# A change to a kernel

A Trainium2 kernel in raw Bass. Each change is traced through the code before it is run; then its result is given, and at the end why.

## The inputs

From the reference program:

~~~python
kernel_name = 'mk_flamingo_gated_d1_seqx_r4_c39f7c'
~~~

The reference program's inputs, by name, type and shape:

~~~text
x: float32 [16, 112, 256]
ctx_1024: float32 [16, 375, 256]
g_xattn: float32 [1]
g_ffn: float32 [1]
L0_xattn_Wq: float32 [256, 1024]
L0_xattn_Wkv: float32 [256, 2048]
L0_xattn_Wo: float32 [1024, 256]
L0_xattn_ln1_w: float32 [256]
L0_xattn_ln1_b: float32 [256]
L0_xattn_ln2_w: float32 [256]
L0_xattn_ln2_b: float32 [256]
L0_ffn_gate_w: float32 [4, 256]
L0_ffn_eg: float32 [4, 688, 256]
L0_ffn_eu: float32 [4, 688, 256]
L0_ffn_ed: float32 [4, 256, 688]
L0_ffn_sg: float32 [688, 256]
L0_ffn_su: float32 [688, 256]
L0_ffn_sd: float32 [256, 688]
~~~

## The kernel

This version passes the check below. Parts that the changes do not touch are left out, as marked.

~~~python
from contextlib import ExitStack
import concourse.bass as bass
from concourse import mybir
ALU = mybir.AluOpType
ACT = mybir.ActivationFunctionType
AX = mybir.AxisListType
F32 = mybir.dt.float32
F32R = mybir.dt.float32r
EPS = 1e-5
P = 128
DH = 64
KT = 4
CT = 3
PAIRS = 8
GB = 4
def flamingo_block(nc, x, ctx_in, g_xattn, g_ffn, Wq, Wkv, Wo, ln_wb,
                   gate_wT, gateT, upT, downT, out):
    B, L, D = x.shape
    S = ctx_in.shape[1]
    INNER = Wq.shape[1]
    E1, _, I = gateT.shape
    E = E1 - 1
    C = D // P
    SK = S + L
    KW = (SK + KT - 1) // KT * KT
    KR = KW // KT
    SR = S // CT
    H = INNER // DH
    assert H == 2 * PAIRS and S % CT == 0 and KW - SK == 1 and C == 2
    N = B * L
    GT = GB * L
    G = B // GB
    MS = [116] * 4 + [112] * 2
# ... lines 34 to 38 left out
    SPLIT = lambda t: t.bitcast(F32)
    with ExitStack() as life:
        def sem(name):
            return life.enter_context(nc.semaphore(name))
        def sb(stack, name, shape, dt=F32):
            return stack.enter_context(nc.sbuf_tensor(name, shape, dt))
# ... lines 45 to 49 left out
        neghalf = sb(life, "neghalf", [P, CT])
# ... lines 51 to 57 left out
        one = ExitStack()
        wkv_h = sb(one, "wkv_h", [P, C, 2 * INNER], F32R)
        wkv_l = sb(one, "wkv_l", [P, C, 2 * INNER], F32R)
        wq = sb(one, "wq", [P, C, INNER])
        lnw = sb(one, "lnw", [P, 4, C])
        ctx_raw = sb(one, "ctx_raw", [SR, CT, D])
        rows = sb(one, "rows", [SR, CT + 1, D])
        st = sb(one, "st", [SR, CT + 1, 6])
        mv = sb(one, "mv", [SR, CT + 1, 2])
        ve = sb(one, "ve", [SR, CT + 1])
        rstd = sb(one, "rstd", [SR, CT + 1])
        lst = sb(one, "lst", [L, 6])
        lmv = sb(one, "lmv", [L, 2])
        lve = sb(one, "lve", [L, 1])
        lrstd = sb(one, "lrstd", [L, 1])
        val = sb(one, "val", [P, C, KW])
# ... lines 74 to 84 stand in the diff
        rsum = sb(one, "rsum", [L, H])
        rinv = sb(one, "rinv", [L, H])
        prob = sb(one, "prob", [L, 4, KW])
        probT = sb(one, "probT", [KR, 4, KT, L])
        o_h = sb(one, "o_h", [P, PAIRS, L], F32R)
        o_l = sb(one, "o_l", [P, PAIRS, L], F32R)
        one.close()
# ... lines 92 to 118 left out
        bank = [life.enter_context(nc.psum_tensor(f"bank{i}", [P, 512], F32)) for i in range(8)]
        bS = bank[0:2]
        bT = bank[2:4]
        bK, bV, bO, bM = bank[4:8]
        gb, ub, yb = bank[0:2], bank[4:6], [bank[6], bank[2]]
        rb = [bank[3], bank[7]]
        x_in, ctx_loaded, small_in, wq_in, out_done = map(sem, (
            "x_in", "ctx_loaded", "small_in", "wq_in", "out_done"))
        wk_in, wv_in, wo_in = map(sem, ("wk_in", "wv_in", "wo_in"))
# ... lines 128 to 143 stand in the diff
            "fstats", "faggr", "fve_done", "frstd_done", "frow_done", "ft_done", "xnT_done"))
        xn_hi_done, xn_lo_done, gated = map(sem, ("xn_hi_done", "xn_lo_done", "gated"))
        route, route_exp, comb_t, comb_c, comb_out = map(sem, (
            "route", "route_exp", "comb_t", "comb_c", "comb_out"))
        cb_in = [sem(f"cb_in{i}") for i in range(2)]
        ffw_in, ffw_hi, ffw_lo, gw_in = map(sem, ("ffw_in", "ffw_hi", "ffw_lo", "gw_in"))
        gate_mm, up_mm, silu_done, h_mul, h_hi_done, h_lo_done, down_mm, y_out, acc_done = map(sem, (
            "gate_mm", "up_mm", "silu_done", "h_mul", "h_hi_done", "h_lo_done", "down_mm", "y_out",
            "acc_done"))
# ... lines 153 to 159 stand in the diff
        W0 = 1
        F0 = 1
        H0 = 2
        D0 = 1
        Y0 = 1
        A0 = 1
        ROUTED = 12
        def piece(g):
            return (P, bass.ds(g * I, I)), (MS[0], bass.ds(g * D + GUW, D))
        LAST = ((MS[4], slice(GUW + 4 * D, FW)),)
# ... lines 170 to 183 stand in the diff
            load_ctx(0)
            sp.dma_start(x1[:, :, :], x.rearrange("b l d -> l b d")).then_inc(x_in, 16)
            sp.dma_start(lnw[:, :, :], ln_wb).then_inc(small_in, 16)
            sp.dma_start(gates[:, 0:1], g_xattn.rearrange("(a n) -> a n", a=1).broadcast_to((P, 1))
                         ).then_inc(small_in, 16)
            sp.dma_start(gates[:, 1:2], g_ffn.rearrange("(a n) -> a n", a=1).broadcast_to((P, 1))
                         ).then_inc(small_in, 16)
            for c in range(C):
                sp.dma_start(raw[:, c * INNER:(c + 1) * INNER],
                             Wkv[c * P:(c + 1) * P, 0:INNER]).then_inc(wk_in, 16)
            sp.dma_start(wq[:, :, :], Wq.rearrange("(c p) n -> p c n", p=P)).then_inc(wq_in, 16)
            for c in range(C):
                sp.dma_start(raw[:, (C + c) * INNER:(C + c + 1) * INNER],
                             Wkv[c * P:(c + 1) * P, INNER:2 * INNER]).then_inc(wv_in, 16)
            load_ctx(1)
            sp.wait_ge(wk_lo, C)
            sp.dma_start(raw[:, 0:PAIRS * D].rearrange("p (j d) -> p j d", j=PAIRS),
                         Wo.rearrange("(j p) d -> p j d", p=P)).then_inc(wo_in, 16)
            with sp.Fori(2, B) as t:
                load_ctx(t)
            def load_expert(k):
                gate = gateT[k, :, :].rearrange("(c p) i -> p c i", p=P)
                up = upT[k, :, :].rearrange("(c p) i -> p c i", p=P)
                for n, w in enumerate((gate, up)):
                    sp.dma_start(raw[:, n * C * I:(n + 1) * C * I].rearrange("p (c i) -> p c i", c=C),
                                 w).then_inc(ffw_in, 16)
                for m0, m1 in ((0, 4), (4, M6)):
                    sp.dma_start(
# ... lines 212 to 214 left out
            def load_comb(k):
                sp.dma_start(cb[k % 2][:, :],
                             comb_dram[(k - 1) * B:k * B, :].rearrange("b l -> (b l)")
                             .partition_broadcast(P)).then_inc(cb_in[k % 2], 16)
            sp.wait_ge(wv_lo, C)
            sp.wait_ge(wo_lo, 1)
            load_expert(0)
            sp.wait_ge(x1_done, X0 + B)
            sp.dma_start(gw[:, :, :], gate_wT.rearrange("(c p) e -> p c e", p=P)
                         ).then_inc(gw_in, 16)
            sp.wait_ge(ffw_lo, PIECES)
            load_expert(1)
            sp.wait_ge(comb_c, 1)
            sp.dma_start(comb_dram, combT[:, :]).then_inc(comb_out, 16)
            sp.wait_ge(comb_out, 16)
            sp.wait_ge(xn_lo_done, G)
            load_comb(1)
            load_comb(2)
            for k in range(2, E1):
                sp.wait_ge(ffw_lo, PIECES * k)
                load_expert(k)
                if k >= 3:
                    sp.wait_ge(y_out, Y0 + C * G * (k - 1))
                    load_comb(k)
            QB = B // 4
            for q in range(4):
                sp.wait_ge(fin, QB * (q + 1))
                sp.dma_start(out[q * QB:(q + 1) * QB, :, :].rearrange("b l d -> l b d"),
                             x1[:, q * QB:(q + 1) * QB, :]).then_inc(out_done, 16)
            sp.wait_ge(out_done, 64)
        @block.tensor
        def _(pe):
            def three(out_ap, w_hi, w_lo, m_hi, m_lo, start, stop):
                pe.matmul(out_ap, w_hi, m_hi, start=start, stop=False)
                pe.matmul(out_ap, w_hi, m_lo, start=False, stop=False)
                return pe.matmul(out_ap, w_lo, m_hi, start=False, stop=stop)
            def turn_rows(t, c, bank_free):
                pe.wait_ge(rows_done, t + 1)
                for s, at_least in bank_free:
                    pe.wait_ge(s, at_least)
                for r in range(CT + 1):
                    n = SR if r < CT else L
                    mm = pe.transpose(bM[:, r * SR:r * SR + n], rows[0:n, r, c * P:(c + 1) * P],
                                      ident[0:n, 0:n])
                mm.then_inc(kvt_done, 1)
            def project_q(t, half, bank_free):
                pe.wait_ge(xq_done, t + 1)
                for s, at_least in bank_free:
                    pe.wait_ge(s, at_least)
                for i in range(4):
                    j = 4 * half + i
                    for c in range(C):
                        mm = pe.matmul(bM[:, i * L:(i + 1) * L], wq[:, c, j * P:(j + 1) * P],
                                       xq[:, c, :], start=(c == 0), stop=(c == C - 1))
                mm.then_inc(qproj, 1)
            def project_k(t, j):
                if j == 0:
# ... lines 272 to 281 stand in the diff
            def project_v(t, i, half):
                last = (i, half) == (PAIRS // 2 - 1, 1)
# ... lines 284 to 290 stand in the diff
                        s = 2 * half + n
                        cols = slice(INNER + 2 * P * i, INNER + 2 * P * (i + 1))
                        keys = slice(s * KR, (s + 1) * KR)
                        mm = three(to[0:KR, n * 2 * P:(n + 1) * 2 * P], kv_h[:, c, keys],
                                   kv_l[:, c, keys], wkv_h[:, c, cols], wkv_l[:, c, cols],
                                   c == 0, c == C - 1)
# ... lines 297 to 320 stand in the diff
                    pe.wait_ge(o_lo_done, O0 + 2 * b + j // 4)
                for s in range(KT):
                    for u in range(2):
                        mm = pe.matmul(bO[DH * u:DH * (u + 1), (j % 4) * L:(j % 4 + 1) * L],
                                       v[:, s, P * j + DH * u:P * j + DH * (u + 1)],
                                       probT[:, (2 * j + u) % 4, s, :],
                                       start=(s == 0), stop=(s == KT - 1))
                mm.then_inc(pv_done, 1)
            def project_out(b, bank_free):
                pe.wait_ge(o_lo_done, O0 + 2 * b + 2)
                for s, at_least in bank_free:
                    pe.wait_ge(s, at_least)
                for j in range(PAIRS):
# ... lines 334 to 341 stand in the diff
                mm.then_inc(ft_done, 1)
            def batch(b, before, next1, next2):
                for j in range(PAIRS):
                    if j > 0:
                        scores(b, j)
                        turn(b, j - 1)
                    if next1:
                        project_k(b + 1, j)
                        if j >= 2:
# ... lines 351 to 367 stand in the diff
                    project_v(b + 1, 3, 1)
# ... lines 369 to 375 stand in the diff
            pe.wait_ge(wq_in, 16)
            project_q(0, 0, [(val_done, 2)])
            pe.wait_ge(wk_lo, C)
# ... lines 379 to 389 stand in the diff
            for i in range(PAIRS // 2):
                project_v(0, i, 0)
                project_v(0, i, 1)
            pe.wait_ge(wo_lo, 1)
            batch(0, False, True, True)
            with pe.Fori(1, B - 2) as b:
                batch(b, True, True, True)
            batch(B - 2, True, True, False)
            batch(B - 1, True, False, False)
            def hidden(k, wt, g, m):
                n = (k * G + g) * M6 + m
                pe.wait_ge(h_mul, n + 1)
                if m == 0:
                    pe.wait_ge(ffw_lo, PIECES * k + PIECES - 1)
                    if isinstance(k, int):
                        pe.wait_ge(xn_lo_done, g + 1)
                for part, to, done in ((0, gb, gate_mm), (1, ub, up_mm)):
                    for c in range(C):
                        cols = slice((C * part + c) * I + MO[m], (C * part + c) * I + MO[m] + MS[m])
                        tok = bass.ds(g * GT, GT)
                        mm = three(to[m % 2][0:MS[m], 0:GT], w_h[wt][:, cols], w_l[wt][:, cols],
                                   xn_h[:, c, tok], xn_l[:, c, tok], c == 0, c == C - 1)
                    mm.then_inc(done, 1)
            def down(k, wt, g, m):
# ... lines 414 to 419 left out
                for c in range(C):
                    cols = slice(GUW + m * D + c * P, GUW + m * D + (c + 1) * P)
                    mm = three(yb[c][:, 0:GT], w_h[wt][0:MS[m], cols], w_l[wt][0:MS[m], cols],
                               h_h[0:MS[m], m, :], h_l[0:MS[m], m, :], m == 0, m == M6 - 1)
                mm.then_inc(down_mm, 1)
            def group(k, wt, g):
                for m in range(M6):
                    hidden(k, wt, g, m)
                    if 1 <= m < M6 - 2:
                        down(k, wt, g, m - 1)
                for m in range(M6 - 3, M6):
                    down(k, wt, g, m)
            def expert(k, wt):
                with pe.Fori(0, G) as g:
# ... lines 434 to 440 stand in the diff
                for c in range(C):
                    mm = pe.matmul(bank[3][0:L, b * E:(b + 1) * E], xnT[:, c, b * L:(b + 1) * L],
                                   gw[:, c, :], start=(c == 0), stop=(c == C - 1))
            mm.then_inc(gated, 1)
            with pe.Fori(G // 2, G) as g:
                group(0, 0, g)
            pe.wait_ge(route, ROUTED)
            pe.transpose(bM[0:E * B, 0:L], comb[:, :, :].rearrange("l e b -> l (e b)"),
# ... lines 449 to 452 left out
            for b in range(B):
# ... lines 454 to 457 left out
                for c in range(C):
                    mm = pe.transpose(rb[u][0:L, c * P:(c + 1) * P],
                                      accT[:, c, b * L:(b + 1) * L], ident[:, :])
                mm.then_inc(yt_done, 1)
        @block.scalar
        def _(act):
            def split_w(dst, src, loaded, at_least, done):
                act.wait_ge(loaded, at_least)
                act.activation(dst, src, ACT.Copy).then_inc(done, 1)
            def values_in(t, c):
                act.wait_ge(kvt_done, 2 * t + c + 1)
                if not (isinstance(t, int) and t == 0):
                    act.wait_ge(kv_hi_done, t)
                    act.wait_ge(kv_lo_done, t)
                    act.wait_ge(xq_done, t)
                act.activation(val[:, c, 0:S], bM[:, 0:S], ACT.Identity,
                               bias=lnw[:, 1, c:c + 1], scale=lnw[:, 0, c:c + 1])
                act.activation(val[:, c, S:SK], bM[:, S:SK], ACT.Identity,
                               bias=lnw[:, 3, c:c + 1], scale=lnw[:, 2, c:c + 1]
# ... lines 477 to 483 stand in the diff
                    act.wait_ge(pv_done, V0 + PAIRS * (t - 1) + 2 * i + 2)
                src = bK if (i, half) == (PAIRS // 2 - 1, 1) else bV
                act.activation(v[:, 2 * half:2 * half + 2, 2 * P * i:2 * P * (i + 1)],
                               src[0:KR, :].rearrange("p (s n) -> p s n", s=2), ACT.Copy
# ... lines 488 to 498 stand in the diff
                    act.activation(prob[:, h % 4, 0:SK], bS[u][0:L, 0:SK], ACT.Exp,
                                   bias=nmax[:, h:h + 1], accum_out=rsum[:, h:h + 1]
                                   ).then_inc(exped, 1)
            def heads_hi(b, half):
                act.wait_ge(pv_done, V0 + PAIRS * b + 4 * half + 4)
                act.wait_ge(wo_done, W0 + b)
                act.activation(o_h[:, 4 * half:4 * half + 4, :],
                               bO[:, 0:4 * L].rearrange("p (j l) -> p j l", j=4), ACT.Copy
                               ).then_inc(o_hi_done, 1)
            def residual_out(b):
                act.wait_ge(ft_done, F0 + b + 1)
                act.activation(xnT[:, :, bass.ds(b * L, L)],
                               bM[:, 0:C * L].rearrange("p (c l) -> p c l", c=C), ACT.Copy
                               ).then_inc(xnT_done, 1)
            def weights_hi(wt, parts):
                for n, cols in parts:
                    i = act.activation(w_h[wt][0:n, cols], raw[0:n, cols], ACT.Copy)
                i.then_inc(ffw_hi, 1)
# ... lines 517 to 524 stand in the diff
                            act.wait_ge(ffw_in, 64)
                            act.wait_ge(vproj, PAIRS * B)
                            act.wait_ge(qproj, 2 * B)
                        weights_hi(0, piece(j - 1) if j < PIECES else LAST)
                    if next1:
                        keys_hi(b + 1, j)
                        if j >= 2:
                            values_out(b + 1, (j - 2) // 2, j % 2)
                        if j == 4:
                            queries_hi(b + 1, 0)
                    if j == 4:
                        heads_hi(b, 0)
                    if next2 and j >= 5 and j < 7:
# ... lines 538 to 543 stand in the diff
                    values_out(b + 1, 3, 1)
                    exps(b + 1, 0)
            act.wait_ge(small_in, 48)
            act.wait_ge(const_set, 4)
            act.activation(tgate[:, :], gates[:, :], ACT.Tanh).then_inc(tanh_done, 1)
            for c in range(C):
                split_w(wkv_h[:, c, 0:INNER], raw[:, c * INNER:(c + 1) * INNER],
# ... lines 551 to 553 left out
            for c in range(C):
                split_w(wkv_h[:, c, INNER:2 * INNER], raw[:, (C + c) * INNER:(C + c + 1) * INNER],
                        wv_in, 16 * C, wv_hi)
            queries_hi(0, 0)
            for j in range(PAIRS):
# ... lines 559 to 561 left out
                if j == 1:
                    exps(0, 0)
# ... lines 564 to 577 left out
            def group(k, wt, g):
# ... lines 579 to 588 left out
                if k == 0:
                    act.wait_ge(down_mm, D0 + (k * G + g + 1) * M6)
                    for c in range(C):
                        act.activation(accT[:, c, bass.ds(g * GT, GT)], yb[c][:, 0:GT],
                                       ACT.Copy).then_inc(y_out, 1)
# ... lines 594 to 605 left out
            act.wait_ge(x1_done, X0 + B)
# ... lines 607 to 611 left out
            act.activation(ex[:, :, :], lg[:, :, :], ACT.Exp).then_inc(route_exp, 1)
            for g in range(G // 2 + 1, G):
                group(0, 0, g)
            weights_hi(1, LAST)
            expert(1, 1)
            expert(2, 0)
            expert(3, 1)
# ... lines 619 to 630 stand in the diff
                for n, r in TILES:
                    i = dve.bn_aggr(mv[0:n, r, :], st[0:n, r, :])
                i.then_inc(aggr, 1)
                dve.wait_ge(aggr, t + 1)
# ... lines 635 to 650 stand in the diff
                plain(dve)
                dve.bn_aggr(lmv[:, :], lst[:, :]).then_inc(laggr, 1)
                dve.wait_ge(laggr, t + 1)
                dve.tensor_scalar(lve[:, :], lmv[:, 1:2], EPS, None, ALU.add
                                  ).then_inc(lvar_eps, 1)
            def latent_norm(t):
                dve.wait_ge(lrstd_done, t + 1)
                dve.tensor_scalar(rows[0:L, CT, :], rows[0:L, CT, :], lmv[:, 0:1], lrstd[:, 0:1],
                                  ALU.subtract, ALU.mult).then_inc(rows_done, 1)
            def split_lo(dst, full, hi, waits, done):
                for s, at_least in waits:
                    dve.wait_ge(s, at_least)
                dve.tensor_tensor(dst, full, SPLIT(hi), ALU.subtract).then_inc(done, 1)
            def values_in_hi(t):
                dve.wait_ge(val_done, 2 * t + 2)
                if not (isinstance(t, int) and t == 0):
# ... lines 667 to 681 stand in the diff
                    dve.wait_ge(scored, H * b + h + 1)
                    dve.tensor_reduce(nmax[:, h:h + 1], bS[u][0:L, 0:SK], AX.X, ALU.max,
                                      negate=True).then_inc(maxed, 1)
# ... lines 685 to 696 stand in the diff
                         o_h[:, js, :], [(o_hi_done, 2 * b + half + 1)], o_lo_done)
            def rows_of(b):
                return x1[:, bass.ds(b, 1), :].rearrange("p a d -> p (a d)")
            def residual(b):
                dve.wait_ge(wo_done, W0 + b + 1)
                dve.scalar_tensor_tensor(rows_of(b), bM[0:L, 0:D], tgate[0:L, 0:1], rows_of(b),
                                         ALU.mult, ALU.add).then_inc(x1_done, 1)
            def residual_stats(b):
                dve.wait_ge(x1_done, X0 + b + 1)
# ... lines 706 to 712 left out
            def residual_norm(b):
                dve.wait_ge(frstd_done, b + 1)
                dve.wait_ge(ft_done, F0 + b)
                dve.tensor_scalar(frow[:, :], rows_of(b), fmv[:, 0:1], frstd[:, 0:1],
                                  ALU.subtract, ALU.mult).then_inc(frow_done, 1)
            def tokens_hi(g):
                tok = slice(g * GT, (g + 1) * GT)
                dve.tensor_copy(xn_h[:, :, tok], xnT[:, :, tok]).then_inc(xn_hi_done, 1)
            def batch(b, before, next1, next2):
# ... lines 722 to 729 stand in the diff
                        keys_lo(b + 1, j)
                        if j == 4:
                            queries_lo(b + 1, 0)
                    if j == 4:
                        heads_lo(b, 0)
                    if before and j == 0:
                        residual_stats(b - 1)
# ... lines 737 to 752 stand in the diff
                    dve.wait_ge(xnT_done, GB)
                    tokens_hi(0)
                if next2:
                    values_in_hi(b + 2)
                if next1:
                    maxima(b + 1, 0)
                    invert(b + 1, 0)
                    invert(b + 1, 1)
# ... lines 761 to 767 stand in the diff
                         wkv_h[:, c, 0:INNER], [(wk_hi, c + 1)], wk_lo)
            values_in_hi(0)
            queries_lo(0, 0)
            for j in range(PAIRS):
                keys_lo(0, j)
                if j == 0:
                    queries_lo(0, 1)
                    row_stats(1)
                if j == 1:
# ... lines 777 to 783 stand in the diff
            batch(0, False, True, True)
            with dve.Fori(1, B - 2) as b:
                batch(b, True, True, True)
            batch(B - 2, True, True, False)
            batch(B - 1, True, False, False)
            residual_stats(B - 1)
            dve.wait_ge(xnT_done, (G - 1) * GB)
# ... lines 791 to 806 left out
            def route_step(n):
# ... lines 808 to 812 left out
                if n == 1:
                    i = dve.tensor_tensor(lg[:, :, :], scores, over_e(lmax[:, :]), ALU.subtract)
# ... lines 815 to 819 left out
                if n == 4:
                    i = dve.tensor_tensor(sc[:, :, :], ex[:, :, :], over_e(wsum[:, :]), ALU.mult)
# ... lines 822 to 827 left out
                if n == 7:
                    i = dve.scalar_tensor_tensor(wsel[:, :, :], rank[:, :, :], 1.5, sc[:, :, :],
                                                 ALU.is_lt, ALU.mult)
# ... lines 831 to 836 left out
                if n == 11:
                    i = dve.tensor_tensor(comb[:, :, :].rearrange("p e b -> p b e"),
                                          wsel[:, :, :], over_e(wsum[:, :]), ALU.mult)
                i.then_inc(route, 1)
            def group(k, wt, g, steps=()):
                for m in range(M6):
# ... lines 843 to 846 left out
                    dve.tensor_tensor(hf[0:MS[m], m % 2, :], ub[m % 2][0:MS[m], 0:GT],
                                      sl[0:MS[m], m % 2, :], ALU.mult).then_inc(h_mul, 1)
# ... lines 849 to 852 left out
                    split_lo(h_l[0:MS[m], m, :], hf[0:MS[m], m % 2, :], h_h[0:MS[m], m, :],
# ... lines 854 to 856 left out
            def weighted(k, wt, g):
                dve.wait_ge(down_mm, D0 + (k * G + g + 1) * M6)
                dve.wait_ge(acc_done, A0 + C * ((k - 1) * G + g))
                for c in range(C):
                    dve.tensor_tensor(ytmp[:, c, :], yb[c][:, 0:GT],
                                      cb[wt][:, bass.ds(g * GT, GT)], ALU.mult
# ... lines 863 to 871 left out
            dve.wait_ge(xnT_done, B)
# ... lines 873 to 876 left out
            dve.tensor_copy(combT[:, :], bM[0:E * B, 0:L]).then_inc(comb_c, 1)
# ... lines 878 to 880 left out
            with dve.Fori(0, B // 2) as i:
                for u in range(2):
                    b = 2 * i + u
                    dve.wait_ge(yt_done, b + 1)
                    dve.scalar_tensor_tensor(rows_of(b), rb[u][0:L, 0:D], tgate[0:L, 1:2],
                                             rows_of(b), ALU.mult, ALU.add).then_inc(fin, 1)
        @block.gpsimd
        def _(pool):
            pool.memset(ident[:, :], 0.0).then_inc(ident0, 1)
            pool.memset(neghalf[:, :], -0.5).then_inc(const_set, 1)
            pool.memset(val[:, :, SK:KW], 0.0).then_inc(const_set, 1)
            pool.memset(prob[:, :, SK:KW], 0.0).then_inc(const_set, 1)
            pool.wait_ge(ident0, 1)
# ... lines 894 to 900 stand in the diff
                pool.sem_inc(s, start)
            pool.wait_ge(const_set, 4)
            def power(dst, src, cols):
                return pool.tensor_tensor(dst, src, cols, ALU.pow)
            def row_rstd(t):
                pool.wait_ge(var_eps, t + 1)
                power(rstd[:, 0:CT], ve[:, 0:CT], neghalf[0:SR, 0:CT])
                power(rstd[0:L, CT:CT + 1], ve[0:L, CT:CT + 1], neghalf[0:L, 0:1]
                      ).then_inc(rstd_done, 1)
# ... lines 910 to 912 left out
            def normalise(b, j):
                for u in range(2):
                    h = 2 * j + u
                    pool.wait_ge(inverted, H * b + h + 1)
                    plain(pool)
                    pool.tensor_scalar(prob[:, h % 4, 0:SK], prob[:, h % 4, 0:SK],
                                       rinv[:, h:h + 1], 1.0, ALU.mult, ALU.mult
                                       ).then_inc(normed, 1)
            def queries_in(t):
                pool.wait_ge(val_done, 2 * t + 2)
                if not (isinstance(t, int) and t == 0):
# ... lines 924 to 926 left out
            def values_in_lo(t):
                pool.wait_ge(kv_hi_done, t + 1)
                pool.tensor_tensor(kv_l[:, :, :], val[:, :, :], SPLIT(kv_h[:, :, :]),
                                   ALU.subtract).then_inc(kv_lo_done, 1)
# ... lines 931 to 933 left out
            def weights_lo(wt, count, parts):
                pool.wait_ge(ffw_hi, count)
                for n, cols in parts:
                    i = pool.tensor_tensor(w_l[wt][0:n, cols], raw[0:n, cols],
                                           SPLIT(w_h[wt][0:n, cols]), ALU.subtract)
                i.then_inc(ffw_lo, 1)
            def tokens_lo(g):
                tok = slice(g * GT, (g + 1) * GT)
                pool.wait_ge(xn_hi_done, g + 1)
                pool.tensor_tensor(xn_l[:, :, tok], xnT[:, :, tok], SPLIT(xn_h[:, :, tok]),
                                   ALU.subtract).then_inc(xn_lo_done, 1)
            def batch(b, before, next1, next2):
                for j in range(PAIRS):
                    if before and j == 1:
# ... lines 948 to 950 left out
                    if not next1 and 1 <= j <= PIECES:
# ... lines 952 to 959 left out
                if next1:
# ... lines 961 to 965 left out
            for c in range(C):
                pool.wait_ge(wv_hi, c + 1)
                pool.tensor_tensor(wkv_l[:, c, INNER:2 * INNER],
                                   raw[:, (C + c) * INNER:(C + c + 1) * INNER],
                                   SPLIT(wkv_h[:, c, INNER:2 * INNER]), ALU.subtract
# ... lines 971 to 977 left out
            pool.tensor_tensor(wo_l[:, :, :], raw[:, 0:PAIRS * D].rearrange("p (j d) -> p j d", j=PAIRS),
                               SPLIT(wo_h[:, :, :]), ALU.subtract).then_inc(wo_lo, 1)
# ... lines 980 to 1015 left out
        both = np.concatenate([np.asarray(shared)[None], np.asarray(routed)])
# ... lines 1017 to 1037 left out
~~~

## The check

Each version is built for the chip and then run in the instruction-level simulator with its race detector on. The run must end, and the outputs must be finite and agree with the reference within bounds. A version can fail by a data race, a semaphore race, a deadlock, NaN or inf, wrong values, a read of memory that it has not written, or a refusal by the build. The simulator fills memory that was never written with NaN and refuses most reads of bytes that still belong to an earlier tile.

## Change 1, to the kernel above

~~~diff
--- before.py
+++ after.py
@@ -74,11 +74,10 @@
         kv_h = sb(one, "kv_h", [P, C, KW], F32R)
         kv_l = sb(one, "kv_l", [P, C, KW], F32R)
         xq = sb(one, "xq", [P, C, L])
-        k_h = sb(one, "k_h", [P, PAIRS, KW], F32R)
-        k_l = sb(one, "k_l", [P, PAIRS, KW], F32R)
+        keys = sb(one, "keys", [P, PAIRS, 2, KW], F32R)
         wo_h = sb(one, "wo_h", [P, PAIRS, D], F32R)
         wo_l = sb(one, "wo_l", [P, PAIRS, D], F32R)
-        q_h = sb(one, "q_h", [P, PAIRS, L], F32R)
+        q_h = sb(one, "q_h", [P, PAIRS, 2, L], F32R)
         q_l = sb(one, "q_l", [P, PAIRS, L], F32R)
         v = sb(one, "v", [KR, KT, INNER])
         nmax = sb(one, "nmax", [L, H])
@@ -128,16 +127,17 @@
         wk_hi, wk_lo, wv_hi, wv_lo, wo_hi, wo_lo = map(sem, (
             "wk_hi", "wk_lo", "wv_hi", "wv_lo", "wo_hi", "wo_lo"))
         ident0, const_set, tanh_done = map(sem, ("ident0", "const_set", "tanh_done"))
-        stats, aggr, var_eps, rstd_done, lat_done = map(sem, (
-            "stats", "aggr", "var_eps", "rstd_done", "lat_done"))
+        stats, aggr, var_eps, rstd_done, lat_done, ctx_norm = map(sem, (
+            "stats", "aggr", "var_eps", "rstd_done", "lat_done", "ctx_norm"))
         lstats, laggr, lvar_eps, lrstd_done, rows_done = map(sem, (
             "lstats", "laggr", "lvar_eps", "lrstd_done", "rows_done"))
         kvt_done, val_done, kv_hi_done, kv_lo_done, xq_done = map(sem, (
             "kvt_done", "val_done", "kv_hi_done", "kv_lo_done", "xq_done"))
         kproj, k_hi_done, k_lo_done, vproj, v_out, qproj, q_hi_done, q_lo_done = map(sem, (
             "kproj", "k_hi_done", "k_lo_done", "vproj", "v_out", "qproj", "q_hi_done", "q_lo_done"))
-        scored, maxed, exped, inverted, normed, turned, turned_out = map(sem, (
-            "scored", "maxed", "exped", "inverted", "normed", "turned", "turned_out"))
+        scored, maxed, exped, inverted, normed, turned, q_dup_done = map(sem, (
+            "scored", "maxed", "exped", "inverted", "normed", "turned", "q_dup_done"))
+        turned_out = [sem(f"turned_out{u}") for u in range(2)]
         pv_done, o_hi_done, o_lo_done, wo_done, x1_done = map(sem, (
             "pv_done", "o_hi_done", "o_lo_done", "wo_done", "x1_done"))
         fstats, faggr, fve_done, frstd_done, frow_done, ft_done, xnT_done = map(sem, (
@@ -153,7 +153,7 @@
         yt_done, fin, waited = map(sem, ("yt_done", "fin", "waited"))
         S0 = 1
         T0 = 3
-        C0 = 2
+        C0 = 1
         V0 = 2
         O0 = 1
         X0 = 1
@@ -170,14 +170,17 @@
         PIECES = 5
         def plain(eng):
             eng.sem_inc(waited, 1)
+        def q_split(n):
+            return [(q_lo_done, n), (q_dup_done, n)]
+        def key_bank(t, j):
+            return bV if isinstance(t, int) and t == 0 and j % 2 else bK
+        HEAD = [slice(DH * u, DH * (u + 1)) for u in range(2)]
         block = life.enter_context(nc.Block())
         @block.sync
         def _(sp):
             def load_ctx(t):
-                if not isinstance(t, int):
-                    sp.wait_ge(lat_done, t)
-                elif t > 0:
-                    sp.wait_ge(lat_done, t)
+                if not (isinstance(t, int) and t == 0):
+                    sp.wait_ge(ctx_norm, CT * t)
                 sp.dma_start(ctx_raw[:, :, :],
                              ctx_in[bass.ds(t, 1), :, :].rearrange("a (c p) d -> p (a c) d", p=SR)
                              ).then_inc(ctx_loaded, 16)
@@ -272,10 +275,12 @@
                     pe.wait_ge(kv_lo_done, t + 1)
                     if not (isinstance(t, int) and t == 0):
                         pe.wait_ge(v_out, PAIRS * t)
-                else:
+                elif not (isinstance(t, int) and t == 0):
                     pe.wait_ge(k_lo_done, PAIRS * t + j)
+                elif j > 1:
+                    pe.wait_ge(k_lo_done, j - 1)
                 for c in range(C):
-                    mm = three(bK[:, 0:KW], wkv_h[:, c, j * P:(j + 1) * P],
+                    mm = three(key_bank(t, j)[:, 0:KW], wkv_h[:, c, j * P:(j + 1) * P],
                                wkv_l[:, c, j * P:(j + 1) * P], kv_h[:, c, :], kv_l[:, c, :],
                                c == 0, c == C - 1)
                 mm.then_inc(kproj, 1)
@@ -284,7 +289,10 @@
                 to = bK if last else bV
                 if last:
                     pe.wait_ge(k_lo_done, PAIRS * (t + 1))
-                elif i or half:
+                elif i == half == 0:
+                    if isinstance(t, int) and t == 0:
+                        pe.wait_ge(k_lo_done, PAIRS)
+                else:
                     pe.wait_ge(v_out, PAIRS * t + 2 * i + half)
                 for n in range(2):
                     for c in range(C):
@@ -297,24 +305,27 @@
                 mm.then_inc(vproj, 1)
             def scores(b, j):
                 pe.wait_ge(k_lo_done, PAIRS * b + j + 1)
-                pe.wait_ge(q_lo_done, 2 * b + j // 4 + 1)
+                for s, at_least in q_split(2 * b + j // 4 + 1):
+                    pe.wait_ge(s, at_least)
                 for u in range(2):
                     pe.wait_ge(exped, H * b + 2 * j + u)
-                    half = slice(DH * u, DH * (u + 1))
-                    three(bS[u][0:L, 0:KW], q_h[half, j, :], q_l[half, j, :],
-                          k_h[half, j, :], k_l[half, j, :], True, True).then_inc(scored, 1)
+                    pe.matmul(bS[u][0:L, 0:KW], q_h[:, j, u, :], keys[:, j, u, :],
+                              start=True, stop=False)
+                    pe.matmul(bS[u][0:L, 0:KW], q_l[HEAD[u], j, :], keys[HEAD[u], j, u, :],
+                              start=False, stop=True).then_inc(scored, 1)
             def turn(b, j):
                 for u in range(2):
                     n = H * b + 2 * j + u
                     pe.wait_ge(normed, n + 1)
-                    pe.wait_ge(turned_out, n + 1)
+                    pe.wait_ge(turned_out[u], PAIRS * b + j + 1)
                     for s in range(KT):
                         mm = pe.transpose(bT[u][0:KR, s * L:(s + 1) * L],
                                           prob[:, (2 * j + u) % 4, s * KR:(s + 1) * KR],
                                           ident[0:L, 0:L])
                     mm.then_inc(turned, 1)
             def weigh(b, j):
-                pe.wait_ge(turned_out, C0 + H * b + 2 * j + 2)
+                for u in range(2):
+                    pe.wait_ge(turned_out[u], C0 + PAIRS * b + j + 1)
                 if j % 2 == 0:
                     pe.wait_ge(v_out, PAIRS * b + j + 2)
                 if j % 4 == 0:
@@ -334,8 +345,10 @@
                     mm = three(bM[0:L, 0:D], o_h[:, j, :], o_l[:, j, :], wo_h[:, j, :],
                                wo_l[:, j, :], j == 0, j == PAIRS - 1)
                 mm.then_inc(wo_done, 1)
-            def turn_ffn(b):
+            def turn_ffn(b, bank_free):
                 pe.wait_ge(frow_done, b + 1)
+                for s, at_least in bank_free:
+                    pe.wait_ge(s, at_least)
                 for c in range(C):
                     mm = pe.transpose(bM[:, c * L:(c + 1) * L], frow[:, c * P:(c + 1) * P],
                                       ident[0:L, 0:L])
@@ -351,17 +364,17 @@
                             project_v(b + 1, (j - 2) // 2, j % 2)
                     if j > 0:
                         weigh(b, j - 1)
-                    if before and j == 2:
-                        turn_ffn(b - 1)
-                    if next1 and j == 4:
-                        project_q(b + 1, 0, [(xnT_done, b)] if before else [])
+                    if next1 and j == 1:
+                        project_q(b + 1, 0, [(x1_done, X0 + b)])
+                    if before and j == 4:
+                        turn_ffn(b - 1, q_split(2 * b + 3) if next1 else [])
                     if next2 and j == 5:
-                        turn_rows(b + 2, 0, [(q_lo_done, 2 * b + 3)])
+                        turn_rows(b + 2, 0, [(xnT_done, b)] if before else q_split(2 * b + 3))
                     if next2 and j == 6:
                         turn_rows(b + 2, 1, [(val_done, 2 * b + 5)])
                 if next1:
                     project_q(b + 1, 1, [(val_done, 2 * b + 6)] if next2
-                              else [(q_lo_done, 2 * b + 3)])
+                              else [(xnT_done, b)])
                 turn(b, PAIRS - 1)
                 if next1:
                     project_v(b + 1, 3, 0)
@@ -369,7 +382,7 @@
                 weigh(b, PAIRS - 1)
                 if next1:
                     scores(b + 1, 0)
-                project_out(b, [(q_lo_done, 2 * b + 4)] if next1 else [(xnT_done, b)])
+                project_out(b, q_split(2 * b + 4) if next1 else [(xnT_done, b)])
             pe.wait_ge(const_set, 4)
             turn_rows(0, 0, [])
             turn_rows(0, 1, [(val_done, 1)])
@@ -379,11 +392,11 @@
             for j in range(PAIRS):
                 project_k(0, j)
                 if j == 0:
-                    project_q(0, 1, [(q_lo_done, 1)])
+                    project_q(0, 1, q_split(1))
                 if j == 1:
                     scores(0, 0)
                 if j == 2:
-                    turn_rows(1, 0, [(q_lo_done, 2)])
+                    turn_rows(1, 0, q_split(2))
                 if j == 3:
                     turn_rows(1, 1, [(val_done, 3)])
             pe.wait_ge(wv_lo, C)
@@ -434,7 +447,7 @@
                     group(k, wt, g)
             with pe.Fori(0, G // 2) as g:
                 group(0, 0, g)
-            turn_ffn(B - 1)
+            turn_ffn(B - 1, [])
             pe.wait_ge(gw_in, 16)
             pe.wait_ge(xnT_done, B)
             for b in range(B):
@@ -477,7 +490,9 @@
                                ).then_inc(val_done, 1)
             def keys_hi(t, j):
                 act.wait_ge(kproj, PAIRS * t + j + 1)
-                act.activation(k_h[:, j, :], bK[:, 0:KW], ACT.Copy).then_inc(k_hi_done, 1)
+                for u in range(2):
+                    act.activation(keys[HEAD[u], j, u, :], key_bank(t, j)[HEAD[u], 0:KW], ACT.Copy
+                                   ).then_inc(k_hi_done, 1)
             def values_out(t, i, half):
                 act.wait_ge(vproj, PAIRS * t + 2 * i + half + 1)
                 if not (isinstance(t, int) and t == 0):
@@ -488,11 +503,27 @@
                                ).then_inc(v_out, 1)
             def queries_hi(t, half):
                 act.wait_ge(qproj, 2 * t + half + 1)
-                act.activation(q_h[:, 4 * half:4 * half + 4, :],
-                               bM[:, 0:4 * L].rearrange("p (j l) -> p j l", j=4), ACT.Copy,
-                               scale=DH ** -0.5).then_inc(q_hi_done, 1)
-            def exps(b, j):
-                for u in range(2):
+                js = slice(4 * half, 4 * half + 4)
+                for u in range(2):
+                    i = act.activation(q_h[HEAD[u], js, u, :],
+                                       bM[HEAD[u], 0:4 * L].rearrange("p (j l) -> p j l", j=4),
+                                       ACT.Copy, scale=DH ** -0.5)
+                i.then_inc(q_hi_done, 1)
+                act.wait_ge(q_hi_done, 2 * t + half + 1)
+                for u in range(2):
+                    i = act.activation(q_h[HEAD[1 - u], js, u, :], SPLIT(q_h[HEAD[u], js, u, :]),
+                                       ACT.Copy)
+                i.then_inc(q_dup_done, 1)
+            def turned_copy(b, j):
+                act.wait_ge(turned, T0 + H * b + 2 * j + 1)
+                act.wait_ge(pv_done, PAIRS * b + j + 1)
+                act.activation(probT[:, 2 * j % 4, :, :],
+                               bT[0][0:KR, 0:KT * L].rearrange("p (s l) -> p s l", s=KT), ACT.Copy
+                               ).then_inc(turned_out[0], 1)
+            def exps(b, j, copy=False):
+                for u in range(2):
+                    if copy and u == 1:
+                        turned_copy(b, j - 1)
                     h = 2 * j + u
                     act.wait_ge(maxed, H * b + h + 1)
                     act.wait_ge(turned, H * b + h)
@@ -517,8 +548,8 @@
             def batch(b, before, next1, next2):
                 for j in range(PAIRS):
                     if j > 0:
-                        exps(b, j)
-                    if before and j == 2:
+                        exps(b, j, True)
+                    if before and j == 5:
                         residual_out(b - 1)
                     if not next1 and 1 <= j <= PIECES:
                         if j == 1:
@@ -538,6 +569,7 @@
                         values_in(b + 2, j - 5)
                 if next1:
                     queries_hi(b + 1, 1)
+                turned_copy(b, PAIRS - 1)
                 heads_hi(b, 1)
                 if next1:
                     values_out(b + 1, 3, 0)
@@ -619,12 +651,15 @@
             last_expert(4)
         @block.vector
         def _(dve):
-            TILES = [(SR, r) for r in range(CT)] + [(L, CT)]
-            def row_stats(t):
-                dve.wait_ge(ctx_loaded, 16 * (t + 1))
+            TILES = [(L, CT)] + [(SR, r) for r in range(CT)]
+            def row_stats(t, part=(0, 1)):
                 xt = x1[:, bass.ds(t, 1), :].rearrange("p a d -> p (a d)")
-                for n, r in TILES:
+                if 0 in part:
+                    dve.wait_ge(ctx_loaded, 16 * (t + 1))
+                for n, r in [t for i in part for t in TILES[2 * i:2 * i + 2]]:
                     i = dve.bn_stats(st[0:n, r, :], ctx_raw[:, r, :] if r < CT else xt)
+                if 1 not in part:
+                    return
                 i.then_inc(stats, 1)
                 dve.wait_ge(stats, t + 1)
                 plain(dve)
@@ -635,16 +670,19 @@
                 dve.tensor_scalar(ve[:, 0:CT], mv[:, 0:CT, 1], EPS, None, ALU.add)
                 dve.tensor_scalar(ve[0:L, CT:CT + 1], mv[0:L, CT, 1:2], EPS, None, ALU.add
                                   ).then_inc(var_eps, 1)
-            def row_norm(t):
-                dve.wait_ge(rstd_done, t + 1)
-                if not (isinstance(t, int) and t == 0):
-                    dve.wait_ge(kvt_done, 2 * t)
+            def row_norm(t, part):
                 xt = x1[:, bass.ds(t, 1), :].rearrange("p a d -> p (a d)")
-                for n, r in TILES:
-                    i = dve.tensor_scalar(rows[0:n, r, :], ctx_raw[:, r, :] if r < CT else xt,
-                                          mv[0:n, r, 0:1], rstd[0:n, r:r + 1],
-                                          ALU.subtract, ALU.mult)
-                i.then_inc(lat_done, 1)
+                if part == 0:
+                    dve.wait_ge(rstd_done, t + 1)
+                    if not (isinstance(t, int) and t == 0):
+                        dve.wait_ge(kvt_done, 2 * t)
+                for n, r in TILES[2 * part:2 * part + 2]:
+                    dve.tensor_scalar(rows[0:n, r, :], ctx_raw[:, r, :] if r < CT else xt,
+                                      mv[0:n, r, 0:1], rstd[0:n, r:r + 1],
+                                      ALU.subtract, ALU.mult
+                                      ).then_inc(lat_done if r == CT else ctx_norm, 1)
+                if part == 1:
+                    return
                 dve.wait_ge(lat_done, t + 1)
                 dve.bn_stats(lst[:, :], rows[0:L, CT, :]).then_inc(lstats, 1)
                 dve.wait_ge(lstats, t + 1)
@@ -667,15 +705,21 @@
                     dve.wait_ge(vproj, PAIRS * t)
                 dve.tensor_copy(kv_h[:, :, :], val[:, :, :]).then_inc(kv_hi_done, 1)
             def keys_lo(t, j):
-                split_lo(k_l[:, j, :], bK[:, 0:KW], k_h[:, j, :],
-                         [(k_hi_done, PAIRS * t + j + 1)], k_lo_done)
+                for u in range(2):
+                    dve.wait_ge(k_hi_done, H * t + 2 * j + u + 1)
+                    i = dve.tensor_tensor(keys[HEAD[1 - u], j, u, :],
+                                          key_bank(t, j)[HEAD[u], 0:KW],
+                                          SPLIT(keys[HEAD[u], j, u, :]), ALU.subtract)
+                i.then_inc(k_lo_done, 1)
             def queries_lo(t, half):
                 dve.wait_ge(q_hi_done, 2 * t + half + 1)
                 js = slice(4 * half, 4 * half + 4)
-                dve.scalar_tensor_tensor(q_l[:, js, :],
-                                         bM[:, 0:4 * L].rearrange("p (j l) -> p j l", j=4),
-                                         DH ** -0.5, SPLIT(q_h[:, js, :]), ALU.mult, ALU.subtract
-                                         ).then_inc(q_lo_done, 1)
+                for u in range(2):
+                    i = dve.scalar_tensor_tensor(
+                        q_l[HEAD[u], js, :],
+                        bM[HEAD[u], 0:4 * L].rearrange("p (j l) -> p j l", j=4), DH ** -0.5,
+                        SPLIT(q_h[HEAD[u], js, u, :]), ALU.mult, ALU.subtract)
+                i.then_inc(q_lo_done, 1)
             def maxima(b, j):
                 for u in range(2):
                     h = 2 * j + u
@@ -685,12 +729,12 @@
             def invert(b, h):
                 dve.wait_ge(exped, S0 + H * b + h + 1)
                 dve.reciprocal(rinv[:, h:h + 1], rsum[:, h:h + 1]).then_inc(inverted, 1)
-            def turned_copy(b, h):
-                dve.wait_ge(turned, T0 + H * b + h + 1)
-                dve.wait_ge(pv_done, PAIRS * b + h // 2 + 1)
-                dve.tensor_copy(probT[:, h % 4, :, :],
-                                bT[h % 2][0:KR, 0:KT * L].rearrange("p (s l) -> p s l", s=KT)
-                                ).then_inc(turned_out, 1)
+            def turned_copy(b, j):
+                dve.wait_ge(turned, T0 + H * b + 2 * j + 2)
+                dve.wait_ge(pv_done, PAIRS * b + j + 1)
+                dve.tensor_copy(probT[:, (2 * j + 1) % 4, :, :],
+                                bT[1][0:KR, 0:KT * L].rearrange("p (s l) -> p s l", s=KT)
+                                ).then_inc(turned_out[1], 1)
             def heads_lo(b, half):
                 js = slice(4 * half, 4 * half + 4)
                 split_lo(o_l[:, js, :], bO[:, 0:4 * L].rearrange("p (j l) -> p j l", j=4),
@@ -722,8 +766,7 @@
                 for j in range(PAIRS):
                     if j > 0:
                         maxima(b, j)
-                        turned_copy(b, 2 * j - 2)
-                        turned_copy(b, 2 * j - 1)
+                        turned_copy(b, j - 1)
                         invert(b, 2 * j)
                         invert(b, 2 * j + 1)
                     if next1:
@@ -737,16 +780,15 @@
                     if before and j == 1:
                         residual_norm(b - 1)
                     if next2:
-                        if j == 2:
-                            row_stats(b + 2)
-                        if j == 3:
-                            row_norm(b + 2)
+                        if j in (1, 2):
+                            row_stats(b + 2, (j - 1,))
+                        if j in (3, 4):
+                            row_norm(b + 2, j - 3)
                         if j == 4:
                             latent_norm(b + 2)
                 if next1:
                     queries_lo(b + 1, 1)
-                turned_copy(b, H - 2)
-                turned_copy(b, H - 1)
+                turned_copy(b, PAIRS - 1)
                 heads_lo(b, 1)
                 if not next1:
                     dve.wait_ge(scored, H * B)
@@ -761,7 +803,8 @@
                 residual(b)
             dve.wait_ge(x_in, 16)
             row_stats(0)
-            row_norm(0)
+            row_norm(0, 0)
+            row_norm(0, 1)
             latent_norm(0)
             for c in range(C):
                 split_lo(wkv_l[:, c, 0:INNER], raw[:, c * INNER:(c + 1) * INNER],
@@ -777,7 +820,8 @@
                     maxima(0, 0)
                     invert(0, 0)
                     invert(0, 1)
-                    row_norm(1)
+                    row_norm(1, 0)
+                    row_norm(1, 1)
                     latent_norm(1)
             values_in_hi(1)
             dve.wait_ge(tanh_done, 1)
@@ -894,7 +938,8 @@
             pool.affine_select(out=ident[:, :], in_=ident[:, :], compare_op=ALU.not_equal,
                                fill=1.0, base=0, pattern=[[-1, P]], channel_multiplier=1
                                ).then_inc(const_set, 1)
-            for s, start in ((exped, S0), (turned, T0), (turned_out, C0), (pv_done, V0),
+            for s, start in ((exped, S0), (turned, T0), (pv_done, V0),
+                             (turned_out[0], C0), (turned_out[1], C0),
                              (o_lo_done, O0), (x1_done, X0), (wo_done, W0), (ft_done, F0),
                              (h_mul, H0), (h_lo_done, H0),
                              (down_mm, D0), (y_out, Y0), (acc_done, A0)):
~~~

### Trace

1. Hunks in order.
 - Buffers: `k_h`, `k_l` become `keys` [P, PAIRS, 2, KW]; `q_h` gains a head axis.
 - Semaphores: `ctx_norm`, `q_dup_done` are new, `turned_out` becomes two, `C0` 2→1.
 - Helpers: `q_split`, `key_bank`, `HEAD`; `load_ctx` waits on `ctx_norm`.
 - `project_k`/`project_v`: for batch 0, odd j use bV.
 - `scores`: two matmuls. `turn`/`weigh`: per-bank counters.
 - `turn_ffn` gets waits and moves to j=4; `project_q(b+1, 0)` moves to j=1.
 - ACT: `keys_hi`, `queries_hi` per head, a duplicate of `q_h`, `turned_copy` for bT[0], `residual_out` at j=5.
 - DVE: `TILES` reordered, `row_stats`/`row_norm` in parts, `keys_lo`/`queries_lo` per head, `turned_copy` for bT[1] only.
 - Pool: start values for both `turned_out`.

2. Arithmetic of `scores`. For u=0, ACT writes `keys[0:64, j, 0]` = k_hi and DVE writes `keys[64:128, j, 0]` = k_lo. `q_h[0:64, j, 0]` is q_hi and the duplicate fills `q_h[64:128, j, 0]`. The 128-row matmul gives q_hi·k_hi + q_hi·k_lo, and the second, on `HEAD[u]`, adds q_l·k_hi. For u=1 the halves swap consistently. These are the same three products, with start only on the first. All bytes are written before use: `k_lo_done` follows both ACT halves and both DVE halves, and `q_split` covers q_l and the duplicate. Column SK comes from val's zero pad.

3. Does the name `keys` collide? `project_v` assigns `keys = slice(...)`, but that is local to `project_v`; `scores` sees the outer tensor.

4. Operand legality. The new ACT and DVE operands are 64 partitions from 0 or 64, with inputs and output in different halves. Dim 0 steps one row. `keys_lo` has one PSUM and one SBUF input, so the two-SBUF-input quadrant hang does not arise. The duplicate reads an F32 view and writes F32R. Nothing here reads PSUM through Pool or DMA.

5. `k_hi_done` now rises 16 per batch. `keys_lo` waits H*t+2j+u+1: (0,0,0)→1, (0,7,1)→16, (1,0,0)→17. H=16, so counts agree. After u=0's increment DVE may read bK partitions 0-63 while ACT reads 64-127. Is this a bank conflict? The Trainium skill's PSUM page says collisions are per bank × 32-partition quadrant and that different quadrants of one bank ran clean. The pieces cover quadrants 0-1 and 2-3, and DVE's u=1 waits for ACT's u=1.

6. Batch 0 key banks. j=0 bK, j=1 bV with no wait (first use in the printed code). j=2 waits `k_lo_done` ≥ 1, so `keys_lo(0,0)` has left bK; j=7 waits ≥ 6, so j=5 has left bV. `project_v(0,0,0)` waits ≥ 8. For t≥1, bV is free through `v_out` ≥ 8t in `project_k(t,0)`, and later j wait 8t+j. The last value half in bK waits 8(t+1).

7. Overwriting q_h. `project_q(b+1,0)` now completes at PE j=1, before `scores(b,3)`. Can `queries_hi(b+1,0)` write `q_h[:,0:4]` too early? ACT still issues it at j=4 after `exps(b,4)`, which waits `maxed` ≥ 16b+10; DVE raised that after `scored` ≥ 16b+10. Scores for pairs 0-4 are finished. The duplicate comes later still, and `queries_lo` follows `maxima(b,4)`. Half 1 is projected after `scores(b,7)`. Old `keys` are safe because `project_k(b+1,j)` follows `scores(b,j)` on PE, whose matmuls complete in order.

8. bM chain in a middle batch b:
 - j=1 `project_q` waits `x1_done` ≥ 1+b, which `residual(b-1)` raised after reading bM.
 - j=4 `turn_ffn` waits q_lo and q_dup ≥ 2b+3.
 - j=5 `turn_rows` waits `xnT_done` ≥ b, from `residual_out(b-1)`.
 - j=6 waits `val_done` 2b+5, then `project_q` half 1 waits 2b+6.
 - `project_out` waits 2b+4.
 For b=0, `xq_done` ≥ 2 implies `val_done` ≥ 4 in `queries_in`, so `turn_rows(1,1)` was read. For B-2, half 1 waits `xnT_done` ≥ b. For B-1, `turn_ffn` follows `frow_done`, which follows `residual(B-2)`.

9. Can PE stall at these waits?
 - At j=4, ACT needs `exps(b,4)`, turn(b,3), `kproj`, `project_v(b+1,1,0)` and `weigh(b,3)`, all issued before `turn_ffn`. DVE's needs are likewise earlier.
 - At j=5, ACT reaches `residual_out` after `exps(b,5)`, whose scores and turn PE issued earlier in j=5; `values_in` comes afterwards.
 - The j=1 `project_q` needs `xq_done` ≥ b+2. The calls of `queries_in` are among left-out Pool lines, so their position is not proven.

10. Turn counters. Start 1: `turn(0,0)` waits 1, `turn(0,1)` waits 2, `turn(b,j)` waits 8b+j+1, so the previous copy in that bank is out. `weigh` waits 1+8b+j+1 on both. ACT's copy waits `turned` 3+16b+2j+1 (head 2j), DVE's +2 (head 2j+1). `pv_done` ≥ 8b+j+1 with V0=2 means `weigh(b,j-2)` is done, which frees probT's slot. ACT puts the copy between the two `exps`; turn(b,j-1) needs inversions from the previous DVE iteration and not the later exp. No cycle appears. The end-of-batch copy precedes `heads_hi(b,1)`, which needs `weigh(b,7)`, so order is right.

11. Row work. `row_norm` raises `ctx_norm` three times and `lat_done` once per t. `load_ctx(1)` waits 3 and `load_ctx(t)` waits 3t, after all context reads. Part 0 writes the latent row, waits `lat_done` ≥ t+1 and continues to the statistics; part 1 returns. `latent_norm` follows part 1, so `rows_done` covers every row. The comprehension's `t` does not leak, so `stats` still waits t+1. Part 0 of `row_stats` holds the `ctx_loaded` wait.

12. Space. `keys` equals the two old buffers; `q_h` grows by 32·L bytes per partition. Later "one" buffers shift, and the overlay of second-phase buffers is in left-out lines. The visible guards include `vproj`, `qproj` and, before `tokens_hi(0)`, `scored` ≥ H*B. The weights' likely region precedes `q_h` and does not shift, but this cannot be totalled.

13. Weighing: no printed line breaks. The riskiest access is ACT and DVE reading one key bank in different halves, closed by the per-head `dve.wait_ge(k_hi_done, H * t + 2 * j + u + 1)`. The remaining risk is the unseen Pool order and overlay. A pass is forecast.

Verdict before the run: it passes the check (chance of passing: 80 in 100).

### Result

The version passed the check.

## Why change 1 passed

A near version failed with a data race:

~~~text
PsumBankConflict: PSUM bank conflict (core 0): DVE READ(bank7) and the earlier Activation READ(bank7) both use PSUM bank 7, partitions 0-31, and nothing orders them: the earlier instruction is Activation instruction #12 and engine DVE is only synchronized with Activation instructions through #11.
Prior Instruction I-2987 : ACT Activation out=[dt.float32r@q_h_set+114688:[[1792, 64], [224, 4], [1, 112]]] in=[dt.float32@bank7_set:[[512, 64], [1, 448]], 0, 0.125, 0] func=ActivationFunctionType.Copy 
[cut]
~~~

From that version to this one:

~~~diff
--- before.py
+++ after.py
@@ -504,10 +504,15 @@
             def queries_hi(t, half):
                 act.wait_ge(qproj, 2 * t + half + 1)
-                for done, moved in ((q_hi_done, 0), (q_dup_done, 1)):
-                    for u in range(2):
-                        i = act.activation(q_h[HEAD[u ^ moved], 4 * half:4 * half + 4, u, :],
-                                           bM[HEAD[u], 0:4 * L].rearrange("p (j l) -> p j l", j=4),
-                                           ACT.Copy, scale=DH ** -0.5)
-                    i.then_inc(done, 1)
+                js = slice(4 * half, 4 * half + 4)
+                for u in range(2):
+                    i = act.activation(q_h[HEAD[u], js, u, :],
+                                       bM[HEAD[u], 0:4 * L].rearrange("p (j l) -> p j l", j=4),
+                                       ACT.Copy, scale=DH ** -0.5)
+                i.then_inc(q_hi_done, 1)
+                act.wait_ge(q_hi_done, 2 * t + half + 1)
+                for u in range(2):
+                    i = act.activation(q_h[HEAD[1 - u], js, u, :], SPLIT(q_h[HEAD[u], js, u, :]),
+                                       ACT.Copy)
+                i.then_inc(q_dup_done, 1)
             def turned_copy(b, j):
                 act.wait_ge(turned, T0 + H * b + 2 * j + 1)
~~~

The place where the near version broke is the handover of bM from ACT to DVE in `queries_hi` and `queries_lo`. DVE waits only `dve.wait_ge(q_hi_done, 2 * t + half + 1)` and then reads bM. So every ACT read of bM in `queries_hi` must be over by that increment, unless ACT waits for DVE's read before it.

The near version raised `q_hi_done` after the first pair of activations, then read bM twice more for the moved halves. Its message fits that. bank7 is bM, and the output starts 114688/1792 = 64 partitions in while the input starts at bM's first partition: the moved copy for u=0. DVE was synchronized through ACT #11, while this copy was #12. The DVE reader is likely the u=0 instruction of `queries_lo`.

The passing version takes the copy from SBUF, `SPLIT(q_h[HEAD[u], js, u, :])`. Its only bM reads in `queries_hi` are the two before `i.then_inc(q_hi_done, 1)`. ACT's own `act.wait_ge(q_hi_done, 2 * t + half + 1)` orders the read-back of `q_h`, and `q_dup_done` in `q_split` holds `scores` until the copy is complete.

The rule comes from the message: two engines' unordered accesses to one bank and the same partitions conflict, reads included. The Trainium skill's PSUM page agrees and reports ScalarE-read with VectorE-read raising the error on trn2.

The trace in hindsight. The forecast was right, but no step closed the decisive pair. Step 7 only says "The duplicate comes later still"; it never sets the duplicate's source against `queries_lo` reading bM. Step 5 did the matching bank test for `keys_hi` and `keys_lo`, and that holds.

Step 4 is false in "with inputs and output in different halves": only `keys_lo` and the duplicate cross halves; `keys_hi`, the first pair in `queries_hi`, and `queries_lo` stay within `HEAD[u]`. Its "64 partitions from 0 or 64" also misses ACT's new `turned_copy`, which reads and writes `KR` partitions from 0.

Step 9 left the position of `queries_in` open and step 12 guessed at "The weights' likely region", both over left-out lines. The pass shows that neither broke the simulator's run; it does not show where the weights lie, and it says nothing of a chip.

To carry over. When a change adds a second ACT read of a PSUM bank that DVE also reads, check, for instance, that the increment DVE waits for comes after the last ACT read of the same quadrants, that ACT waits for DVE's read before the added one, or that the added read takes its data from SBUF.
